# Attention phase: q and k row loads moved from the ScalarE queue to the sync queue, with the GpSimd row copies rescheduled

A Trainium2 kernel in raw Bass, reviewed for correctness before it was run.

## The reference

~~~python
import numpy as np
import jax
import jax.numpy as jnp
def _softmax(x, axis=-1):
    return jax.nn.softmax(x, axis=axis)
def _gelu(x):
    return jax.nn.gelu(x, approximate=True)
def _silu(x):
    return jax.nn.silu(x)
def _sigmoid(x):
    return jax.nn.sigmoid(x)
def _layernorm(x, axis=-1, eps=1e-05):
    m = jnp.mean(x, axis=axis, keepdims=True)
    v = jnp.var(x, axis=axis, keepdims=True)
    return (x - m) / jnp.sqrt(v + eps)
def _scatter_add(tgt, idx, src, axis=0):
    return tgt.at[idx].add(src)
def _segment_sum(src, seg, n):
    return jax.ops.segment_sum(src, seg, n)
kernel_name = 'mk_adaln_d1_jaxref_r4_66d669'
def setup_inputs(seed: int=0):
    np.random.seed(seed)
    _w = jnp.asarray
    def _L0_attn_setup():
        import jax, jax.numpy as jnp
        import numpy as np
        H = 16
        E = 256
        D = E // H
        M = 256
        EPS = 1e-12
        key = jax.random.key(seed)
        ks = jax.random.split(key, 12)
        s = 0.02
        B, S = (8, 256)
        return {'hidden_states': jax.random.normal(ks[0], (B, S, E), jnp.float32), 'Wq': jax.random.normal(ks[1], (E, E), jnp.float32) * s, 'bq': jnp.zeros((E,), jnp.float32), 'Wk': jax.random.normal(ks[2], (E, E), jnp.float32) * s, 'bk': jnp.zeros((E,), jnp.float32), 'Wv': jax.random.normal(ks[3], (E, E), jnp.float32) * s, 'bv': jnp.zeros((E,), jnp.float32), 'dist_emb': jax.random.normal(ks[4], (2 * M - 1, D), jnp.float32) * s, 'Wo': jax.random.normal(ks[5], (E, E), jnp.float32) * s, 'bo': jnp.zeros((E,), jnp.float32), 'ln_gamma': jnp.ones((E,), jnp.float32), 'ln_beta': jnp.zeros((E,), jnp.float32)}
    _L0_attn_in = _L0_attn_setup()
    def _L0_ffn_setup():
        import jax, jax.numpy as jnp
        import numpy as np
        B, T, D_IN, D_OUT = (4, 512, 256, 256)
        N_EXPERTS, N_ACTIVE = (8, 2)
        key = jax.random.key(seed)
        k1, k2, k3, k4, k5 = jax.random.split(key, 5)
        s_in = 1.0 / np.sqrt(D_IN)
        x = jax.random.normal(k1, (B, T, D_IN), dtype=jnp.float32)
        w_router = jax.random.uniform(k2, (N_EXPERTS, D_IN), jnp.float32, -s_in, s_in)
        b_router = jax.random.uniform(k3, (N_EXPERTS,), jnp.float32, -s_in, s_in)
        w_experts = jax.random.uniform(k4, (N_EXPERTS, D_OUT, D_IN), jnp.float32, -s_in, s_in)
        b_experts = jax.random.uniform(k5, (N_EXPERTS, D_OUT), jnp.float32, -s_in, s_in)
        return {'x': x, 'w_router': w_router, 'b_router': b_router, 'w_experts': w_experts, 'b_experts': b_experts}
    _L0_ffn_in = _L0_ffn_setup()
    _L0_c = _w((lambda *s: np.random.randn(*s).astype(np.float32) * 0.05)(16, 256))
    _L0_wmod = _w((lambda *s: np.random.randn(*s).astype(np.float32) * 0.05)(256, 6 * 256) * 256 ** (-0.5))
    _d = {'L0_attn_hidden_states': _L0_attn_in['hidden_states'], 'L0_attn_Wq': _L0_attn_in['Wq'], 'L0_attn_bq': _L0_attn_in['bq'], 'L0_attn_Wk': _L0_attn_in['Wk'], 'L0_attn_bk': _L0_attn_in['bk'], 'L0_attn_Wv': _L0_attn_in['Wv'], 'L0_attn_bv': _L0_attn_in['bv'], 'L0_attn_dist_emb': _L0_attn_in['dist_emb'], 'L0_attn_Wo': _L0_attn_in['Wo'], 'L0_attn_bo': _L0_attn_in['bo'], 'L0_attn_ln_gamma': _L0_attn_in['ln_gamma'], 'L0_attn_ln_beta': _L0_attn_in['ln_beta'], 'L0_ffn_w_router': _L0_ffn_in['w_router'], 'L0_ffn_b_router': _L0_ffn_in['b_router'], 'L0_ffn_w_experts': _L0_ffn_in['w_experts'], 'L0_ffn_b_experts': _L0_ffn_in['b_experts'], 'L0_c': _L0_c, 'L0_wmod': _L0_wmod}
    _x0 = _d['L0_attn_hidden_states']
    _d['L0_attn_hidden_states'] = jax.random.normal(jax.random.fold_in(jax.random.key(seed), 1), (16, 512, 256), dtype=_x0.dtype)
    del _x0
    return _d
def reference(L0_attn_hidden_states, L0_attn_Wq, L0_attn_bq, L0_attn_Wk, L0_attn_bk, L0_attn_Wv, L0_attn_bv, L0_attn_dist_emb, L0_attn_Wo, L0_attn_bo, L0_attn_ln_gamma, L0_attn_ln_beta, L0_ffn_w_router, L0_ffn_b_router, L0_ffn_w_experts, L0_ffn_b_experts, L0_c, L0_wmod):
    def _L0_attn_ref(hidden_states, Wq, bq, Wk, bk, Wv, bv, dist_emb, Wo, bo, ln_gamma, ln_beta):
        import jax, jax.numpy as jnp
        import numpy as np
        H = 16
        E = 256
        D = E // H
        M = 256
        EPS = 1e-12
        B, S, _ = hidden_states.shape
        def heads(x):
            return x.reshape(B, S, H, D).transpose(0, 2, 1, 3)
        q = heads(hidden_states @ Wq + bq)
        k = heads(hidden_states @ Wk + bk)
        v = heads(hidden_states @ Wv + bv)
        scores = jnp.einsum('bhqd,bhkd->bhqk', q, k)
        pos_l = jnp.arange(S)[:, None]
        pos_r = jnp.arange(S)[None, :]
        dist_idx = pos_l - pos_r + M - 1
        pos_emb = dist_emb[dist_idx]
        rel_q = jnp.einsum('bhld,lrd->bhlr', q, pos_emb)
        rel_k = jnp.einsum('bhrd,lrd->bhlr', k, pos_emb)
        scores = (scores + rel_q + rel_k) / jnp.sqrt(jnp.asarray(D, scores.dtype))
        probs = jax.nn.softmax(scores, axis=-1)
        ctx = jnp.einsum('bhqk,bhkd->bhqd', probs, v)
        ctx = ctx.transpose(0, 2, 1, 3).reshape(B, S, E)
        h = ctx @ Wo + bo + hidden_states
        mu = jnp.mean(h, axis=-1, keepdims=True)
        var = jnp.mean(jnp.square(h - mu), axis=-1, keepdims=True)
        out = (h - mu) * jax.lax.rsqrt(var + EPS) * ln_gamma + ln_beta
        return out
    def _L0_ffn_ref(x, w_router, b_router, w_experts, b_experts):
        import jax, jax.numpy as jnp
        import numpy as np
        B, T, D_IN, D_OUT = (4, 512, 256, 256)
        N_EXPERTS, N_ACTIVE = (8, 2)
        gamma = jax.nn.softmax(jnp.einsum('btd,ed->bte', x, w_router) + b_router, axis=-1)
        _, expert_ids = jax.lax.top_k(gamma, N_ACTIVE)
        mask = (expert_ids[..., None] == jnp.arange(N_EXPERTS)).any(axis=-2)
        y_all = jnp.einsum('btd,eod->bteo', x, w_experts) + b_experts
        y = jnp.einsum('bte,bteo->bto', mask.astype(x.dtype), y_all)
        return y
    x = L0_attn_hidden_states
    mod = (_silu(L0_c) @ L0_wmod).reshape(L0_c.shape[0], 6, 1, -1)
    sa, ca, ga, sb, cb, gb = (mod[:, 0], mod[:, 1], mod[:, 2], mod[:, 3], mod[:, 4], mod[:, 5])
    ga = (2 * (ga >= 0) - 1) * jnp.maximum(jnp.abs(ga), 0.25)
    gb = (2 * (gb >= 0) - 1) * jnp.maximum(jnp.abs(gb), 0.25)
    h = _layernorm(x, axis=-1) * (1 + ca) + sa
    x = x + ga * _L0_attn_ref(h, L0_attn_Wq, L0_attn_bq, L0_attn_Wk, L0_attn_bk, L0_attn_Wv, L0_attn_bv, L0_attn_dist_emb, L0_attn_Wo, L0_attn_bo, L0_attn_ln_gamma, L0_attn_ln_beta)
    h = _layernorm(x, axis=-1) * (1 + cb) + sb
    x = x + gb * _L0_ffn_ref(h, L0_ffn_w_router, L0_ffn_b_router, L0_ffn_w_experts, L0_ffn_b_experts)
    return x
_drawn_inputs = setup_inputs
def setup_inputs(seed=0):
    import zlib
    import numpy as np
    out = dict(_drawn_inputs(seed))
    spreads = {'L0_attn_bq': (0.0, 0.8),
     'L0_attn_bk': (0.0, 2.0),
     'L0_attn_bv': (0.0, 0.38),
     'L0_attn_bo': (0.0, 0.308),
     'L0_attn_ln_gamma': (1.0, 0.2),
     'L0_attn_ln_beta': (0.0, 0.1)}
    factors = {'L0_attn_Wq': 8.0,
     'L0_attn_Wk': 8.0,
     'L0_attn_Wv': 7.136,
     'L0_attn_dist_emb': 8.0,
     'L0_attn_Wo': 3.45,
     'L0_ffn_b_experts': 4.674}
    for name, (base, spread) in spreads.items():
        noise = np.random.default_rng([zlib.crc32(name.encode()), seed]).standard_normal(out[name].shape)
        drawn = base * np.exp(spread * noise) if base else spread * noise
        out[name] = jnp.asarray(drawn.astype(out[name].dtype))
    for name, factor in factors.items():
        out[name] = (out[name] * factor).astype(out[name].dtype)
    return out
~~~

## The kernel before

This version passed the check below.

Parts that the change does not touch are left out, as marked.

~~~python
from contextlib import ExitStack
import concourse.bass as bass
from concourse import mybir
F32 = mybir.dt.float32
BF16 = mybir.dt.bfloat16
U32 = mybir.dt.uint32
ALU = mybir.AluOpType
ACT = mybir.ActivationFunctionType
P = 128
NB, S, E = 16, 512, 256
H = 16
D = E // H
M = 256
KC = E // P
TT = S // P
NE = 8
EPS_LN = 1e-5
EPS_ATTN = 1e-12
A_PARTS = (0, 1, 2, 0, 1, 0)
B_PARTS = (0, 0, 0, 1, 1, 2)
ROWS = len(A_PARTS) * D
D_B_PARTS = (0, 0, 1, 1, 0, 2)
COPIED = 2 * D
LOADED = ((0, 0, 2 * D), (4 * D, 2 * D, D), (5 * D, 0, D))
SD = 3 * D
GB = P // H
NG = NB // GB
CW = 64
NC = S // CW
TB = 128
NT = S // TB
TAB = 2 * S
WIN = 2 * TB
RPITCH = NT * TB * TB + 1024
SA, CA1, GAG, GAB, SB, CB1, GB_ = range(7)
NMOD = 7
# ... lines 37 to 49 left out
A_RUNS, B_RUNS = rows_of(A_PARTS), rows_of(B_PARTS)
T_PAIR = 2 * D
T_Q_LOADED, T_Q_COPY = ((0, 0, T_PAIR), (4 * D, 2 * D, D), (5 * D, 0, D)), T_PAIR
T_K_LOADED, T_K_COPY = ((0, 0, T_PAIR), (2 * D, 2 * D, D), (3 * D, 0, D)), 2 * T_PAIR
def modulation(nc, ins, mod_d, tab_d):
    ctx = ExitStack()
    with ctx:
        def sb(name, shape, dt=F32):
            return ctx.enter_context(nc.sbuf_tensor(name, shape, dt))
        def sem(name):
            return ctx.enter_context(nc.semaphore(name))
# ... lines 61 to 79 left out
        pm = ctx.enter_context(nc.psum_tensor("m_psum", [NB, 3, 512], F32))
# ... lines 81 to 90 left out
        with nc.Block() as block:
            @block.sync
            def _(sp):
# ... lines 94 to 99 left out
                for row, part in enumerate(D_B_PARTS):
                    sp.dma_start(tab_d[row * D:(row + 1) * D, :], parts[:, part, :]).then_inc(stored, 16)
                sp.wait_ge(mod_done, 1)
                sp.dma_start(mod_d[:, :, :], mod[:]).then_inc(stored, 16)
                sp.wait_ge(stored, 16 * (len(D_B_PARTS) + 1))
            @block.scalar
            def _(act_e):
# ... lines 107 to 163 left out
def projections(nc, ins, mod_d, h_d, qs_d, ks_d, qf_d, v_d, nb=NB):
    ctx = ExitStack()
    with ctx:
        def sb(name, shape, dt=F32):
            return ctx.enter_context(nc.sbuf_tensor(name, shape, dt))
        def ps(name, shape):
            return ctx.enter_context(nc.psum_tensor(name, shape, F32))
        def sem(name):
            return ctx.enter_context(nc.semaphore(name))
# ... lines 173 to 220 left out
        with nc.Block() as block:
# ... lines 222 to 252 left out
            def _(pool):
                def load(pair, u):
                    b = 2 * pair + u
                    later(pool, h_done, b - 1)
# ... lines 257 to 284 left out
            def _(pe):
                pe.wait_ge(ident_done, 1)
                pe.wait_ge(w_loaded, 96)
                def turn(pair, u):
# ... lines 289 to 291 left out
                    for t in range(TT):
                        for c in range(KC):
                            last = nc.tensor.transpose(pT[:, c, t * P:(t + 1) * P], h[:, u, t, c * P:(c + 1) * P],
                                                       ident[:])
                    last.then_inc(tr_done, 1)
                def make_qk(pair, u):
                    b = 2 * pair + u
                    pe.wait_ge(hT_done, b + 1)
                    for i in range(2):
                        later(pe, q32_done, 2 * (b - 1) + i + 1)
                        for c in range(KC):
                            for k in range(KC):
                                last = nc.tensor.matmul(pQ[:, i, c, :], wqk[:, i, k, c * P:(c + 1) * P],
                                                        hT[:, u, k, :], start=(k == 0), stop=(k == KC - 1))
                        last.then_inc(qk_done, 1)
                def make_v(pair, u):
                    b = 2 * pair + u
                    later(pe, vs_done, b)
                    for t in range(TT):
                        for k in range(KC):
                            last = nc.tensor.matmul(pV[:, t, :], hT[:, u, k, t * P:(t + 1) * P], wv[:, k, :],
                                                    start=(k == 0), stop=(k == KC - 1))
                    last.then_inc(v_done, 1)
# ... lines 315 to 328 left out
            def _(act):
# ... lines 330 to 339 left out
                def split(pair, u, more=True, more_roots=True):
# ... lines 341 to 354 left out
                    for i in range(2):
                        if i == 1 and more_roots:
                            take_root(pair + 1, u)
                        act.wait_ge(rest_done, 2 * b + i + 1)
# ... lines 359 to 370 left out
            def _(dve):
                dve.wait_ge(w_loaded, 96)
                NSTEP = 7
# ... lines 374 to 426 left out
def distances(nc, tab_d, qs_d, ks_d, r_d, ng=NG):
    ctx = ExitStack()
    with ctx:
        def sb(name, shape, dt=F32):
            return ctx.enter_context(nc.sbuf_tensor(name, shape, dt))
        def sem(name):
            return ctx.enter_context(nc.semaphore(name))
        UNIT = 1024
        QL = UNIT // TB
        KR = UNIT // TB
        NU = TB * TB // UNIT
        HU = NU // 2
        LEAD = 4
        NP = 8
        LOADS = 16 * len(LOADED)
# ... lines 442 to 445 left out
        pq = [ctx.enter_context(nc.psum_tensor(f"d_pq{u}", [P, QL, TB], F32)) for u in range(2)]
        pk = [ctx.enter_context(nc.psum_tensor(f"d_pk{u}", [P, KR, TB], F32)) for u in range(2)]
# ... lines 448 to 457 left out
        NCOL = ng * NT
        NTILE = NCOL * NT
# ... lines 460 to 464 left out
        with nc.Block() as block:
            @block.gpsimd
            def _(pool):
                def load_win(col, base, lc):
                    later(pool, q_units, NU * (NT * (col - 1) + lc + 1))
                    pool.dma_start(win[lc][:], tab_d[:, bass.ds(base + lc * TB, WIN)]).then_inc(win_loaded[lc], 16)
                def load_k(col, u):
                    later(pool, k_units, NU * (NT * col - 1) + HU * (u + 1))
                    for row, stored, rows in LOADED:
                        pool.dma_start(k[u][row:row + rows, :, :].rearrange("r (b h) w -> r b (h w)", b=GB),
                                       ks_d[col // NT, (col % NT) * 2 + u][:, stored:stored + rows, :, :]
                                       .rearrange("b r h w -> r b (h w)")).then_inc(k_loaded[u], 16)
                def copy(x, loaded, uses, copied):
# ... lines 478 to 493 left out
                for tile in range(NTILE):
                    col, lc = tile // NT, tile % NT
                    more = col + 1 < NCOL
                    if lc == NT - 1 and more:
                        copy_k(col + 1, 0)
                    copy_q(tile, 1)
                    if lc == NT - 1 and more:
                        copy_k(col + 1, 1)
                    if lc == NT - 2 and more:
                        load_k(col + 1, 0)
                    if tile + 1 < NTILE:
                        copy_q(tile + 1, 0)
                    if lc == NT - 2 and more:
                        load_k(col + 1, 1)
                    if more:
                        load_win(col + 1, base(col + 1), lc)
            @block.tensor
            def _(pe):
                def q_unit(col, lc, n):
# ... lines 513 to 516 left out
                    for a in range(QL):
                        l = n * QL + a
                        rhs = bass.AP(win[lc], l + TB - 1, [[WIN, ROWS], [-1, TB]])
                        last = nc.tensor.matmul(pq[n % 2][:, a, :], q[u][:, :, l % CW], rhs, start=True, stop=True)
                    last.then_inc(q_units, 1)
                def k_unit(col, lc, n):
                    u, tile = n // HU, NT * col + lc
                    if n % HU == 0 and lc == 0:
                        pe.wait_ge(k_copied[u], col + 1)
                    if n == 0:
                        pe.wait_ge(win_loaded[lc], 16 * (col + 1))
                    later(pe, k_out, NU * tile + n - 1)
                    for a in range(KR):
                        c = n * KR + a
                        last = nc.tensor.matmul(pk[n % 2][:, a, :], k[u][:, :, c % CW],
                                                win[lc][:, TB - 1 - c:2 * TB - 1 - c], start=True, stop=True)
                    last.then_inc(k_units, 1)
                def column(col, last=False):
                    for lc in range(NT):
                        more = not (last and lc == NT - 1)
                        for n in range(NU + LEAD):
                            if n < NU:
                                q_unit(col, lc, n)
                            if n >= LEAD and more:
                                k_unit(col + (lc + 1) // NT, (lc + 1) % NT, n - LEAD)
                for n in range(NU):
# ... lines 543 to 545 left out
            def _(act):
                def load_q(col, lc, u):
                    later(act, q_units, NU * (NT * col + lc - 1) + HU * (u + 1))
                    for row, stored, rows in LOADED:
                        act.dma_start(q[u][row:row + rows, :, :].rearrange("r (b h) w -> r b (h w)", b=GB),
                                      qs_d[col // NT, 2 * lc + u][:, stored:stored + rows, :, :]
                                      .rearrange("b r h w -> r b (h w)")).then_inc(q_loaded[u], 16)
                def fill(col, lc):
                    tile = NT * col + lc
                    for n in range(NU):
# ... lines 556 to 559 left out
                        nc.scalar.activation(r[lc % 2][:, :, n * KR:(n + 1) * KR], pk[n % 2][:].rearrange("p r l -> p l r"),
                                             ACT.Copy).then_inc(k_out, 1)
                        if n % HU == HU - 1 - LEAD % HU and not (isinstance(tile, int) and tile == 0):
                            load_q(col, lc, n // HU)
                def column(col, last=False):
                    for lc in range(1, NT):
                        fill(col, lc)
                    if not last:
                        fill(col + 1, 0)
                for u in range(2):
# ... lines 570 to 584 left out
            def _(sp):
                def store(g, tile, u):
                    UP = NU // NP
                    for p in range(NP):
                        sp.wait_ge(q_added, NU * (g * NT * NT + tile) + UP * (p + 1))
                        part = TB // NP
                        to = r_d[g][tile // NT, :, bass.ds(tile % NT * TB * TB + p * part * TB, part * TB)]
                        sp.dma_start(to, r[u][:, p * part:(p + 1) * part, :].rearrange("n l r -> n (l r)")
                                     ).then_inc(r_stored[u][p], 16)
# ... lines 594 to 600 left out
def attention(nc, qf_d, ks_d, v_d, r_d, cT_d, nb=NB):
    ctx = ExitStack()
    with ctx:
        def sb(name, shape, dt=F32):
            return ctx.enter_context(nc.sbuf_tensor(name, shape, dt))
        def ps(name, shape):
            return ctx.enter_context(nc.psum_tensor(name, shape, F32))
        def sem(name):
            return ctx.enter_context(nc.semaphore(name))
        GH = 4
        CT = P // GH
        U = 2 * GH
        RR = 6
        RING = 2
        SLOTS = 2 * H
        NH, NGR = nb * H, nb * H // GH
        BG = H // GH
        GT = GH * TT
        ident = sb("t_ident", [P, P])
        qa = sb("t_qa", [ROWS, 1, SLOTS, S], BF16)
        kb = sb("t_kb", [ROWS, NC, SLOTS, CW], BF16)
        vv = sb("t_v", [P, 2, GH, TT, D])
        vx = sb("t_vx", [P, 2, GH, TT, 2, D])
        r = sb("t_r", [P, RR, NT, TT, TB])
        neg = sb("t_neg", [P, RING, TT, S])
        low = sb("t_low", [P, RING, TT])
        eT = sb("t_eT", [P, 2, GH, TT, TT, P])
        CS = 3
        cs = sb("t_cs", [P, CS, S])
        inv = sb("t_inv", [P, TT, GH])
        wide = sb("t_wide", [P, GT, CT])
        tiny = sb("t_tiny", [P, 8])
        p_s = [ps(f"t_ps{i}", [P, S]) for i in range(2)]
        p_t = [ps(f"t_pt{i}", [P, 2, TT, P]) for i in range(2)]
        p_c = ps("t_pc", [P, S])
        p_i = ps("t_pi", [P, S])
        ident_zero = sem("t_ident_zero")
        ident_done = sem("t_ident_done")
        batch_loaded = sem("t_batch_loaded")
        BATCH = 16 * (len(T_Q_LOADED) + len(T_K_LOADED))
        COPIES = (10, 11, 12, 14)
        batch_copied = sem("t_batch_copied")
        v_loaded = [sem(f"t_v_loaded{i}") for i in range(2)]
        v_copied = sem("t_v_copied")
        r_loaded = [sem(f"t_r_loaded{i}") for i in range(RR)]
        HEAD = 16 * NT
        scored = sem("t_scored")
        added = sem("t_added")
        pool_sub = sem("t_pool_sub")
        act_sub = sem("t_act_sub")
        turned = sem("t_turned")
        exped = sem("t_exped")
        weighed = sem("t_weighed")
        emptied = sem("t_emptied")
        summed = sem("t_summed")
        inverted = sem("t_inverted")
        widened = sem("t_widened")
        spread = sem("t_spread")
        scaled = sem("t_scaled")
        ctx_stored = [sem(f"t_ctx_stored{i}") for i in range(CS)]
        STORE = 16 * GH
        def rounds(engine, step_of, heads_after):
            for step in range(2):
                for j in range(U):
                    step_of(step, j)
            for step in range(2, NH // U):
                for j in range(U):
                    step_of(step, j)
            for j in range(heads_after):
                step_of(NH // U, j)
        with nc.Block() as block:
            @block.gpsimd
            def _(pool):
                nc.gpsimd.memset(vx[:], 1.0).then_inc(ident_zero, 1)
                nc.gpsimd.memset(ident[:], 0.0).then_inc(ident_zero, 1)
                pool.wait_ge(ident_zero, 2)
                nc.gpsimd.affine_select(out=ident[:], in_=ident[:], compare_op=ALU.not_equal, fill=1.0,
# ... lines 678 to 682 left out
                def copy_v(step, k):
                    G = 2 * step + k
                    pool.wait_ge(v_loaded[k], 16 * (step + 1))
                    later(pool, weighed, TT * (G - 1))
                    nc.gpsimd.tensor_copy(vx[:, k, :, :, 0, :], vv[:, k]).then_inc(v_copied, 1)
                def widen(G):
                    pool.wait_ge(inverted, G + 1)
                    later(pool, spread, G)
                    nc.gpsimd.tensor_copy(wide[:], inv[:].rearrange("p t j -> p (t j)").unsqueeze(2)
                                          .to_broadcast([P, GT, CT])).then_inc(widened, 1)
                def head(step, j):
                    n = U * step + j
                    fixed = isinstance(n, int)
                    if not fixed or n < NH:
                        for t in range(2):
                            subtract(n, j, t)
                    if j % GH == 1 and (not fixed or 2 * GH <= n):
                        widen(2 * step + j // GH - 2)
                    if j % GH == 1 and (not fixed or n < NH):
                        copy_v(step, j // GH)
                def copy_rows(b, i, subtracted):
                    heads = slice(b % 2 * H + GH * i, b % 2 * H + GH * (i + 1))
                    pool.wait_ge(batch_loaded, BATCH * (b + 1))
                    later(pool, pool_sub, subtracted)
                    nc.gpsimd.tensor_copy(
                        qa[T_Q_COPY:T_Q_COPY + T_PAIR, 0, heads, :].rearrange("r h w -> r (h w)").bitcast(F32),
                        qa[0:T_PAIR, 0, heads, :].rearrange("r h w -> r (h w)").bitcast(F32)).then_inc(batch_copied, 1)
                    pool.wait_ge(batch_copied, 2 * (BG * b + i) + 1)
                    nc.gpsimd.tensor_copy(
                        kb[T_K_COPY:T_K_COPY + T_PAIR, :, heads, :].rearrange("r c h w -> r c (h w)").bitcast(F32),
                        kb[0:T_PAIR, :, heads, :].rearrange("r c h w -> r c (h w)").bitcast(F32)).then_inc(batch_copied, 1)
                    pool.wait_ge(batch_copied, 2 * (BG * b + i) + 2)
                pool.wait_ge(ident_done, 1)
                for i in range(BG):
                    copy_rows(0, i, 0)
                for n in range(NH + GH + 2):
                    head(n // U, n % U)
                    b, j = n // H + 1, n % H
                    if b < nb and j in COPIES:
                        copy_rows(b, COPIES.index(j), 2 * (n + 1))
            @block.sync
            def _(sp):
                def load_r(g, n, j):
                    later(sp, added, TT * (n - RR + 1))
                    for c in range(NT):
                        src = r_d[g][c, n - g * P, 0:NT * TB * TB].rearrange("(p x) -> p x", x=TT * TB)
                        sp.dma_start(r[:, n % RR, c].rearrange("p t r -> p (t r)"), src).then_inc(r_loaded[n % RR], 16)
                def load_v(b, k):
                    G = BG * b + k
                    later(sp, v_copied, G - 1)
                    sp.dma_start(vv[:, k % 2].rearrange("p h t d -> p (h t d)"),
                                 v_d[b, :, k * GH:(k + 1) * GH].rearrange("p h t d -> p (h t d)")
                                 ).then_inc(v_loaded[k % 2], 16)
                def store(b, k):
                    sp.wait_ge(scaled, BG * b + k + 1)
                    G = BG * b + k
                    for j in range(GH):
                        row = (GH * k + j) * D
                        sp.dma_start(cT_d[b, row:row + D, :], cs[j * CT:j * CT + D, G % CS, :]
                                     ).then_inc(ctx_stored[G % CS], 16)
                def batch(g, pair, u):
                    b = 2 * pair + u
                    for j in range(H):
                        load_r(g, H * b + j, j)
                        k = j // GH
                        if j % GH == 0:
                            load_v(b, k)
                        if j % GH == 1 and BG * b + k >= 4:
                            store(b + (k - 4) // BG, (k - 4) % BG)
                for g in range(NG):
                    first, last = g * GB // 2, (g + 1) * GB // 2 - 1
                    for u in range(2):
                        batch(g, first, u)
                    for pair in range(first + 1, last):
                        for u in range(2):
                            batch(g, pair, u)
                    for u in range(2):
                        batch(g, last, u)
                for k in range(BG - 4, BG):
                    store(nb - 1, k)
                for i in range(CS):
                    sp.wait_ge(ctx_stored[i], STORE * ((NGR - 1 - i) // CS + 1))
            @block.tensor
            def _(pe):
                pe.wait_ge(ident_done, 1)
                def score(n, j, t):
                    later(pe, added, TT * n + t - 1)
                    lhs = qa[:, 0, n % SLOTS, :].rearrange("r (p t) -> r t p", t=TT)[:, t, :]
                    nc.tensor.matmul(p_s[t % 2][:], lhs, kb[:, :, n % SLOTS, :],
                                     start=True, stop=True).then_inc(scored, 1)
                def turn(n, j, t):
                    if t < 2:
                        pe.wait_ge(pool_sub, 2 * n + t + 1)
                    else:
                        pe.wait_ge(act_sub, 2 * n + t - 1)
                    if t % 2 == 0:
                        later(pe, exped, 2 * n + t // 2 - 1)
                    for c in range(TT):
                        last = nc.tensor.transpose(p_t[t // 2][:, t % 2, c, :],
                                                   neg[:, j % RING, t, c * P:(c + 1) * P], ident[:])
                    last.then_inc(turned, 1)
                def weigh(G, par, c):
                    if c == 0:
                        pe.wait_ge(exped, 2 * GH * (G + 1))
                        pe.wait_ge(v_copied, G + 1)
                        later(pe, emptied, G)
                    for j in range(GH):
                        last = nc.tensor.matmul(p_c[j * CT:(j + 1) * CT, :],
                                                vx[:, par, j, c].rearrange("p o d -> p (o d)"),
                                                eT[:, par, j, c].rearrange("p t q -> p (t q)"),
                                                start=(c == 0), stop=(c == TT - 1))
                    last.then_inc(weighed, 1)
                def sums(G):
                    pe.wait_ge(emptied, G + 1)
                    later(pe, scaled, G)
                    for t in range(TT):
                        last = nc.tensor.transpose(p_i[:, t * P:(t + 1) * P], cs[:, G % CS, t * P:(t + 1) * P], ident[:])
                    last.then_inc(summed, 1)
                def widen(G):
                    pe.wait_ge(widened, G + 1)
                    for t in range(TT):
                        last = nc.tensor.transpose(p_i[:, t * P:(t + 1) * P],
                                                   wide[:, t * GH:(t + 1) * GH, :].rearrange("p j w -> p (j w)"), ident[:])
                    last.then_inc(spread, 1)
                def head(step, j):
                    n = U * step + j
                    fixed = isinstance(n, int)
                    for t in range(TT):
                        k = TT * j + t
                        nxt = n + (t + 1) // TT
                        if not fixed or nxt < NH:
                            score(nxt, j + (t + 1) // TT, (t + 1) % TT)
                        if not fixed or 1 <= n <= NH:
                            turn(n - 1, j - 1, t)
                        G = 2 * step + k // GT - 1
                        if k % GT in (6, 14) and 0 <= G < NGR:
                            for c in range(2):
                                weigh(G, (k // GT - 1) % 2, (k % GT - 6) // 4 + c)
                        G = 2 * step + k // GT - 2
                        if k % GT == 4 and (not fixed or 0 <= G < NGR):
                            sums(G)
                        if k % GT == 9 and (not fixed or 0 <= G < NGR):
                            widen(G)
                pe.wait_ge(batch_copied, 2)
                score(0, 0, 0)
                def batch(b, last=False):
                    for s in range(H // U):
                        for j in range(U):
                            if j % GH == GH - 1 and not (last and s == H // U - 1 and j == U - 1):
                                pe.wait_ge(batch_copied, 2 * (BG * b + (U * s + j) // GH + 2))
                            head(H // U * b + s, j)
                batch(0)
# ... lines 835 to 840 left out
            def _(dve):
                def add(n, j, t, step):
                    dve.wait_ge(scored, TT * n + t + 1)
                    if t == 0:
                        dve.wait_ge(r_loaded[n % RR], HEAD * (n // RR + 1))
                    later(dve, turned, TT * (n - RING) + t + 1)
                    nc.vector.memset(tiny[:, t:t + 1], 0.0)
                    nc.vector.tensor_tensor_reduce(out=neg[:, j % RING, t, :].rearrange("p (c r) -> p c r", r=TB),
                                                   in0=p_s[t % 2][:].rearrange("p (c r) -> p c r", r=TB),
                                                   in1=r[:, n % RR, :, t, :], scale=-0.25,
                                                   scalar=3.0e38, op0=ALU.add, op1=ALU.min,
                                                   accum_out=low[:, j % RING, t:t + 1]).then_inc(added, 1)
# ... lines 853 to 859 left out
                def head(step, j):
                    n = U * step + j
                    fixed = isinstance(n, int)
                    for t in range(TT):
                        k = TT * j + t
                        if not fixed or n < NH:
                            add(n, j, t, step)
                        G = 2 * step + k // GT - 2
                        if k % GT == 5 and (not fixed or 0 <= G < NGR):
                            invert(G)
                        if k % GT == 11 and (not fixed or 0 <= G < NGR):
                            scale(G)
                rounds(dve, head, GH + 3)
            @block.scalar
            def _(act):
                def subtract(n, j, t):
                    act.wait_ge(added, TT * n + t + 1)
                    nc.scalar.activation(neg[:, j % RING, t, :], neg[:, j % RING, t, :], ACT.Identity,
                                         bias=low[:, j % RING, t:t + 1], scale=-1.0).then_inc(act_sub, 1)
                def exp(n, j, half, G):
                    act.wait_ge(turned, TT * n + 2 * half + 2)
                    if j % GH == 0 and half == 0:
                        later(act, weighed, TT * (G - 1))
                    to = eT[:, j // GH % 2, j % GH, :, 2 * half:2 * half + 2, :].rearrange("p c t q -> p t c q")
                    nc.scalar.activation(to, p_t[half][:], ACT.Exp, scale=(1.0 if half else -1.0)).then_inc(exped, 1)
                def empty(G):
                    act.wait_ge(weighed, TT * (G + 1))
                    later(act, ctx_stored[G % CS], STORE * (G // CS))
                    nc.scalar.activation(cs[:, G % CS, :], p_c[:], ACT.Copy).then_inc(emptied, 1)
                def head(step, j):
                    n = U * step + j
                    fixed = isinstance(n, int)
                    if not fixed or n < NH:
                        subtract(n, j, 2)
                    if not fixed or 1 <= n <= NH:
                        exp(n - 1, (j - 1) % U, 1, 2 * step + (j - 1) // GH)
                    if not fixed or n < NH:
                        subtract(n, j, 3)
                        exp(n, j, 0, 2 * step + j // GH)
                    if j % GH == GH - 1 and (not fixed or 7 <= n):
                        empty(2 * step + j // GH - 1)
                pieces = [(qa, qf_d, run) for run in T_Q_LOADED] + [(kb, ks_d, run) for run in T_K_LOADED]
                def load(b, piece):
                    u = b % 2
                    g, b8 = b // GB, b % GB
                    tensor, src, (row, stored, rows) = pieces[piece]
                    act.dma_start(tensor[row:row + rows, :, bass.ds(u * H, H), :].rearrange("r n h w -> r n (h w)"),
                                  src[g, :, b8, stored:stored + rows, :, :].rearrange("n r h w -> r n (h w)")
                                  ).then_inc(batch_loaded, 16)
                def batch(b, last=False):
                    for s in range(H // U):
                        for j in range(U):
                            head(H // U * b + s, j)
                            for piece in range(len(pieces)):
                                if 3 * piece // 2 == U * s + j and not last:
                                    if piece == 0:
                                        later(act, scored, TT * H * b)
                                    load(b + 1, piece)
                for piece in range(len(pieces)):
                    load(0, piece)
                batch(0)
                for b in range(1, nb - 1):
                    batch(b)
                batch(nb - 1, last=True)
                for j in range(GH):
                    head(NH // U, j)
def experts(nc, ins, mod_d, h_d, cT_d, out, nb=NB):
    ctx = ExitStack()
    with ctx:
        def sb(name, shape, dt=F32):
            return ctx.enter_context(nc.sbuf_tensor(name, shape, dt))
        def ps(name, shape):
            return ctx.enter_context(nc.psum_tensor(name, shape, F32))
        def sem(name):
            return ctx.enter_context(nc.semaphore(name))
        EP = NE // 2
        NV = EP - 1
        SEG = 32
        BR = 3 * SEG
        ident = sb("e_ident", [P, P])
        identb = sb("e_identb", [P, P], BF16)
        wo = sb("e_wo", [P, KC, E])
        bo = sb("e_bo", [P, E])
        wr = sb("e_wr", [P, KC, NE])
        br = sb("e_br", [P, NE])
        we = sb("e_we", [P, KC, NE * E])
        be = sb("e_be", [BR, E])
        be_rest = sb("e_be_rest", [BR, E])
        be_part = sb("e_be_part", [BR, 3, E], BF16)
        bias = sb("e_bias", [BR, E], BF16)
        number = sb("e_number", [P, NE])
        h = sb("e_h", [P, 2, TT, E])
        x = sb("e_x", [P, 2, TT, E])
        md = sb("e_mod", [P, 2, 4, E])
        gb = sb("e_gb", [P, 2, E])
        cT = sb("e_cT", [P, 2, KC, S])
# ... lines 956 to 997 left out
        NW = 16 * 4
# ... lines 999 to 1023 left out
        NY = 4
# ... lines 1025 to 1030 left out
        with nc.Block() as block:
            @block.sync
            def _(sp):
                def load(b):
                    u = b % 2
                    later(sp, attn_done, b - 1)
# ... lines 1037 to 1043 left out
                sp.dma_start(bo[:], ins["bo"].partition_broadcast(P)).then_inc(bo_loaded, 16)
                load(0)
                sp.dma_start(wr[:], ins["wr"].rearrange("(k p) n -> p k n", p=P)).then_inc(w_loaded, 16)
                sp.dma_start(br[:], ins["br"].partition_broadcast(P)).then_inc(w_loaded, 16)
# ... lines 1048 to 1050 left out
                for k in range(KC):
                    sp.dma_start(we[:, k, :], ins["we"][k * P:(k + 1) * P, :]).then_inc(w_loaded, 16)
                load(1)
                for b in range(2, nb):
                    load(b)
            @block.gpsimd
            def _(pool):
# ... lines 1058 to 1111 left out
                for u in range(2):
                    pool.wait_ge(y_stored[u], 16 * (nb // 2))
            @block.tensor
            def _(pe):
                pe.wait_ge(ident_done, 1)
                pe.wait_ge(wo_loaded, 16)
                def project(b):
# ... lines 1119 to 1121 left out
                    for t in range(TT):
                        for k in range(KC):
                            last = nc.tensor.matmul(pA[:, t, :], cT[:, u, k, t * P:(t + 1) * P], wo[:, k, :],
                                                    start=(k == 0), stop=(k == KC - 1))
                    last.then_inc(attn_done, 1)
                def turn_h2(b):
                    pe.wait_ge(h2_done, b + 1)
                    later(pe, mT_out, b)
                    for t in range(TT):
                        for c in range(KC):
                            last = nc.tensor.transpose(pT[:, c, t * P:(t + 1) * P], h2[:, t, c * P:(c + 1) * P], ident[:])
                    last.then_inc(h2_turned, 1)
                def route(b):
                    u = b % 2
                    pe.wait_ge(h2T_out, b + 1)
                    for t in range(TT):
                        for k in range(KC):
                            last = nc.tensor.matmul(pR[:, t, :], h2T[:, u, k, t * P:(t + 1) * P], wr[:, k, :],
                                                    start=(k == 0), stop=(k == KC - 1))
                    last.then_inc(routed, 1)
                def turn_mask(b):
                    pe.wait_ge(mask_done, b + 1)
                    for t in range(TT):
                        last = nc.tensor.transpose(pM[:, t, :], mask3[:, b % 2, t].rearrange("p s e -> p (s e)"), identb[:])
                    last.then_inc(mask_turned, 1)
                def biases(b):
                    pe.wait_ge(mT_out, b + 1)
                    pe.wait_ge(a_done, min(b + 2, nb))
                    for t in range(TT):
                        last = nc.tensor.matmul(pA[:, t, :], mT[:, t, :], bias[:], start=True, stop=True)
                    last.then_inc(bias_done, 1)
                def expert(b, t, first, last_n):
                    u = b % 2
                    for n in range(first, last_n):
# ... lines 1156 to 1164 left out
                        for k in range(KC):
                            last = nc.tensor.matmul(pX[n][:], h2T[:, u, k, t * P:(t + 1) * P],
                                                    we[:, k, n * 2 * E:(n + 1) * 2 * E], start=(k == 0), stop=(k == KC - 1))
                        last.then_inc(x_unit, 1)
# ... lines 1169 to 1242 left out
            def _(dve):
                NSTEP = 8
# ... lines 1245 to 1247 left out
                def split_biases():
# ... lines 1249 to 1257 left out
                    for s in range(3):
                        rows = slice(s * SEG, (s + 1) * SEG)
                        nc.vector.tensor_copy(bias[rows, :], be_part[rows, s]).then_inc(be_done, 1)
                def normalise(src, factor, term, dst, eps, b, i, free, between=lambda: None):
                    count = [0]
                    def then(instruction):
# ... lines 1264 to 1363 left out
def program(nc, ins, out):
    def scratch(name, shape, dt=F32):
        return nc.dram_tensor(name, shape, dt, kind="Internal").ap()
# ... lines 1367 to 1380 left out
def kernel(**inputs):
# ... lines 1382 to 1400 left out
    for name, array in arrays.items():
        array = np.ascontiguousarray(array)
        maps["in_" + name] = array
        ins[name] = nc.dram_tensor("in_" + name, array.shape, mybir.dt.from_np(array.dtype), kind="ExternalInput").ap()
    out = nc.dram_tensor("out_x", (NB, S, E), F32, kind="ExternalOutput").ap()
# ... lines 1406 to 1408 left out
~~~

## The change

The change takes the issue of the six row loads per batch (three into `qa`, three into `kb`) off ScalarE, which is busy with subtractions and exponentials, and gives it to the sync engine beside the loads of `r`. The loads of the next batch are spread over heads 5 to 10 of the current batch. `AHEAD = RR - 1` is chosen so that the wait inside `load_r` already covers the reuse of the slots. The GpSimd copies that complete the rows move later, to heads 12, 14, 15 and 18, so that the last one falls into the following batch.

~~~diff
--- before.py
+++ after.py
@@ -637,9 +637,10 @@
         ident_zero = sem("t_ident_zero")
         ident_done = sem("t_ident_done")
         batch_loaded = sem("t_batch_loaded")
         BATCH = 16 * (len(T_Q_LOADED) + len(T_K_LOADED))
-        COPIES = (10, 11, 12, 14)
+        COPIES = (12, 14, 15, 18)
+        AHEAD = RR - 1
         batch_copied = sem("t_batch_copied")
         v_loaded = [sem(f"t_v_loaded{i}") for i in range(2)]
         v_copied = sem("t_v_copied")
         r_loaded = [sem(f"t_r_loaded{i}") for i in range(RR)]
@@ -716,11 +717,12 @@
                 for i in range(BG):
                     copy_rows(0, i, 0)
                 for n in range(NH + GH + 2):
                     head(n // U, n % U)
-                    b, j = n // H + 1, n % H
-                    if b < nb and j in COPIES:
-                        copy_rows(b, COPIES.index(j), 2 * (n + 1))
+                    for i in range(BG):
+                        b, j = divmod(n - COPIES[i], H)
+                        if j == 0 and 0 <= b < nb - 1:
+                            copy_rows(b + 1, i, 2 * (n + 1))
             @block.sync
             def _(sp):
                 def load_r(g, n, j):
                     later(sp, added, TT * (n - RR + 1))
@@ -739,17 +741,31 @@
                     for j in range(GH):
                         row = (GH * k + j) * D
                         sp.dma_start(cT_d[b, row:row + D, :], cs[j * CT:j * CT + D, G % CS, :]
                                      ).then_inc(ctx_stored[G % CS], 16)
+                pieces = [(qa, qf_d, run) for run in T_Q_LOADED] + [(kb, ks_d, run) for run in T_K_LOADED]
+                def load_rows(b, piece):
+                    u = b % 2
+                    g, b8 = b // GB, b % GB
+                    tensor, src, (row, stored, rows) = pieces[piece]
+                    sp.dma_start(tensor[row:row + rows, :, bass.ds(u * H, H), :].rearrange("r n h w -> r n (h w)"),
+                                  src[g, :, b8, stored:stored + rows, :, :].rearrange("n r h w -> r n (h w)")
+                                  ).then_inc(batch_loaded, 16)
                 def batch(g, pair, u):
                     b = 2 * pair + u
                     for j in range(H):
                         load_r(g, H * b + j, j)
+                        if b + 1 < nb and 0 <= j - AHEAD < len(pieces):
+                            if j == AHEAD:
+                                later(sp, scored, TT * H * b)
+                            load_rows(b + 1, j - AHEAD)
                         k = j // GH
                         if j % GH == 0:
                             load_v(b, k)
                         if j % GH == 1 and BG * b + k >= 4:
                             store(b + (k - 4) // BG, (k - 4) % BG)
+                for piece in range(len(pieces)):
+                    load_rows(0, piece)
                 for g in range(NG):
                     first, last = g * GB // 2, (g + 1) * GB // 2 - 1
                     for u in range(2):
                         batch(g, first, u)
@@ -897,27 +913,12 @@
                         subtract(n, j, 3)
                         exp(n, j, 0, 2 * step + j // GH)
                     if j % GH == GH - 1 and (not fixed or 7 <= n):
                         empty(2 * step + j // GH - 1)
-                pieces = [(qa, qf_d, run) for run in T_Q_LOADED] + [(kb, ks_d, run) for run in T_K_LOADED]
-                def load(b, piece):
-                    u = b % 2
-                    g, b8 = b // GB, b % GB
-                    tensor, src, (row, stored, rows) = pieces[piece]
-                    act.dma_start(tensor[row:row + rows, :, bass.ds(u * H, H), :].rearrange("r n h w -> r n (h w)"),
-                                  src[g, :, b8, stored:stored + rows, :, :].rearrange("n r h w -> r n (h w)")
-                                  ).then_inc(batch_loaded, 16)
                 def batch(b, last=False):
                     for s in range(H // U):
                         for j in range(U):
                             head(H // U * b + s, j)
-                            for piece in range(len(pieces)):
-                                if 3 * piece // 2 == U * s + j and not last:
-                                    if piece == 0:
-                                        later(act, scored, TT * H * b)
-                                    load(b + 1, piece)
-                for piece in range(len(pieces)):
-                    load(0, piece)
                 batch(0)
                 for b in range(1, nb - 1):
                     batch(b)
                 batch(nb - 1, last=True)
~~~

## The check

The check is the build for the chip, then a run in the instruction-level simulator with its race detector on. The run must end, and the outputs must be finite and agree with the reference within bounds. The ways it can end:

A. it passes
B. a data race: two accesses to the same memory (SBUF, PSUM or DRAM) that nothing orders, a PSUM bank conflict among them
C. a semaphore race: a wait that different increments can meet, or an increment or clear that is not ordered with a wait and can change what the wait sees
D. deadlock or hang: instructions wait on each other for ever, whether the build finds the cycle, the simulator stops, or the run times out
E. NaN or inf turns up in an output or on the way
F. wrong values: finite, but they differ from the reference by more than the check allows
G. a read of memory that was never written or still holds another tile's data, or an access out of bounds
H. the build refuses the kernel: no space, an operand or instruction that the hardware rules do not allow, or a check of the builder such as low-precision accumulation
I. the chip stops the program with an error

## The review, before the run

**Slot reuse in `qa` and `kb`, b >= 1: safe.** Batch b+1 overwrites the slots of batch b-1. At j = 5, `load_r` waits for `added >= TT * (16b + 5 - 5) = 64b`, and `later(sp, scored, TT * H * b)` repeats the condition on the scores. All scores of batch b-1 are therefore done. Those scores followed that batch's copies through the PE waits on `batch_copied`.

**Copies against scores: safe.** The copies for batch b+1 run after Pool heads 16b+12, +14, +15 and +18. PE needs them at heads 16b+15, +19, +23 and +27. The new `divmod` gives `j == 0` only at those heads, and `0 <= b` rejects n = 2 for i = 3. The order of pieces is kept, so the waits `2 * (BG * b + i) + 1` and `+ 2` still match. Piece 3 writes slots of the other parity from the loads then in flight.

**Deadlock: none found.** The last load, at j = 10, needs `added >= 4 * (16b + 5)`, while Pool needs the rows after head 12 and PE at head 15. The store at j = 9 needs `scaled >= 4b - 1`, which DVE reaches in head 16b+2. The `load_v` waits refer to copies several heads back.

**Shapes, names and access patterns: safe.** The DMA patterns are the same as before, the indices are Python integers, and `pieces` is defined in the sync function. Numerics are unchanged.

**`batch_loaded`: the doubtful place.** One semaphore counts the loads of every batch. Six DMAs of 16 give `BATCH` = 96, and Pool's `copy_rows(0, i, 0)` waits for `batch_loaded >= 96`. This is sound only if no load of batch 1 can increment before batch 0 has reached 96.

In the old code, ScalarE ran `head(0, 0)` before `load(1, 0)`. That head's `subtract` waits for `added >= 3`, which needs a score. The score needs `batch_copied`, and therefore Pool's wait for 96.

The sync stream for b = 0 now runs as follows:
- It issues `load_rows(0, 0..5)` with no wait.
- `load_r` for n = 0 to 4 asks for `added >= TT * (n - 5)`, which is negative and so no wait.
- `load_v(0, 0)` and `load_v(0, 1)` ask for `v_copied >= -1` and `>= 0`, which is no wait.
- No store is issued, because `BG * b + k >= 4` is false.
- At j = 5, `load_r` asks for `added >= 4 * (5 - 6 + 1) = 0`.
- `later(sp, scored, TT * H * b)` asks for 0.
- `load_rows(1, 0)` is issued and adds 16 to `batch_loaded`.

Nothing between the six loads of batch 0 and this seventh load waits for anything. Up to 112 increments can thus be outstanding against a wait for 96. Five loads of batch 0 plus piece 0 of batch 1 can meet it, as can mixtures of partial completions. Pool could then copy rows, and release PE to score, while a batch 0 piece is still landing.

Issue on one queue does not close this. The Trainium skill's page "DMA: Bandwidth & Descriptors" says that completion is not FIFO per issuing engine, and that two DMAs in flight on one semaphore can fill each other's count. The rest of the file respects this, with `r_loaded` per ring slot, `v_loaded` per parity and `ctx_stored` per slot.

From j = 6 on, `load_r` waits for `added >= 4`, which does imply that batch 0 was loaded. For b >= 1, `scored >= 64b` implies Pool's first wait for `96 * (b + 1)`. The later repeats of that wait, for pieces 1 to 3, are no longer all ordered before the next batch's increments. That is harmless to the data, because Pool has already seen the value, but it is looser than before.

In simulated time the seventh load sits behind 24 `r` loads and two `v` loads, so the values would probably come out right. The failure should be the race detector's report on `batch_loaded`.

Least trust: the first `load_rows(b + 1, ...)` of batch 0 against Pool's wait for 96.

Chances: A 15%, B 7%, C 73%, D 2%, E 0.5%, F 1%, G 0.5%, H 0.5%, I 0.5%.

Forecast: C.

## The result

The version failed with a semaphore race.

~~~text
SemaphoreRace: SP (I-16917) increments semaphore 171:t_batch_loaded from 96 to 112 and is not ordered after Pool (I-15099)'s wait for it >= 96, which can be met by SP (I-16885) (incremented it to 16), SP (I-16886) (incremented it to 32), SP (I-16887) (incremented it to 48), SP (I-16888) (incremented it to 64), SP (I-16889) (incremented it to 80), SP (I-16890) (incremented it to 96) and also by SP (I-16886) (incremented it to 32), SP (I-16887) (incremented it to 48), SP (I-16888) (incremented it to 64), SP (I-16889) (incremented it to 80), SP (I-16890) (incremented it to 96) and this update: on hardware the wait may pass after either.
~~~

## The repair

A later version passed the same check. Against the failing version:

~~~diff
--- before.py
+++ after.py
@@ -630,19 +630,19 @@
         inv = sb("t_inv", [P, TT, GH])
         wide = sb("t_wide", [P, GT, CT])
         tiny = sb("t_tiny", [P, 8])
         p_s = [ps(f"t_ps{i}", [P, S]) for i in range(2)]
         p_t = [ps(f"t_pt{i}", [P, 2, TT, P]) for i in range(2)]
         p_c = ps("t_pc", [P, S])
         p_i = ps("t_pi", [P, S])
         ident_zero = sem("t_ident_zero")
         ident_done = sem("t_ident_done")
-        batch_loaded = sem("t_batch_loaded")
+        batch_loaded = [sem(f"t_batch_loaded{u}") for u in range(2)]
         BATCH = 16 * (len(T_Q_LOADED) + len(T_K_LOADED))
         COPIES = (12, 14, 15, 18)
         AHEAD = RR - 1
         batch_copied = sem("t_batch_copied")
         v_loaded = [sem(f"t_v_loaded{i}") for i in range(2)]
         v_copied = sem("t_v_copied")
         r_loaded = [sem(f"t_r_loaded{i}") for i in range(RR)]
         HEAD = 16 * NT
         scored = sem("t_scored")
@@ -697,19 +697,19 @@
                     if not fixed or n < NH:
                         for t in range(2):
                             subtract(n, j, t)
                     if j % GH == 1 and (not fixed or 2 * GH <= n):
                         widen(2 * step + j // GH - 2)
                     if j % GH == 1 and (not fixed or n < NH):
                         copy_v(step, j // GH)
                 def copy_rows(b, i, subtracted):
                     heads = slice(b % 2 * H + GH * i, b % 2 * H + GH * (i + 1))
-                    pool.wait_ge(batch_loaded, BATCH * (b + 1))
+                    pool.wait_ge(batch_loaded[b % 2], BATCH * (b // 2 + 1))
                     later(pool, pool_sub, subtracted)
                     nc.gpsimd.tensor_copy(
                         qa[T_Q_COPY:T_Q_COPY + T_PAIR, 0, heads, :].rearrange("r h w -> r (h w)").bitcast(F32),
                         qa[0:T_PAIR, 0, heads, :].rearrange("r h w -> r (h w)").bitcast(F32)).then_inc(batch_copied, 1)
                     pool.wait_ge(batch_copied, 2 * (BG * b + i) + 1)
                     nc.gpsimd.tensor_copy(
                         kb[T_K_COPY:T_K_COPY + T_PAIR, :, heads, :].rearrange("r c h w -> r c (h w)").bitcast(F32),
                         kb[0:T_PAIR, :, heads, :].rearrange("r c h w -> r c (h w)").bitcast(F32)).then_inc(batch_copied, 1)
                     pool.wait_ge(batch_copied, 2 * (BG * b + i) + 2)
@@ -743,19 +743,19 @@
                         sp.dma_start(cT_d[b, row:row + D, :], cs[j * CT:j * CT + D, G % CS, :]
                                      ).then_inc(ctx_stored[G % CS], 16)
                 pieces = [(qa, qf_d, run) for run in T_Q_LOADED] + [(kb, ks_d, run) for run in T_K_LOADED]
                 def load_rows(b, piece):
                     u = b % 2
                     g, b8 = b // GB, b % GB
                     tensor, src, (row, stored, rows) = pieces[piece]
                     sp.dma_start(tensor[row:row + rows, :, bass.ds(u * H, H), :].rearrange("r n h w -> r n (h w)"),
                                   src[g, :, b8, stored:stored + rows, :, :].rearrange("n r h w -> r n (h w)")
-                                  ).then_inc(batch_loaded, 16)
+                                  ).then_inc(batch_loaded[u], 16)
                 def batch(g, pair, u):
                     b = 2 * pair + u
                     for j in range(H):
                         load_r(g, H * b + j, j)
                         if b + 1 < nb and 0 <= j - AHEAD < len(pieces):
                             if j == AHEAD:
                                 later(sp, scored, TT * H * b)
                             load_rows(b + 1, j - AHEAD)
                         k = j // GH
~~~

## Why

**The lines.** Every batch's row loads end in `.then_inc(batch_loaded, 16)`, and Pool waits with `pool.wait_ge(batch_loaded, BATCH * (b + 1))`. With three runs for q and three for k, `BATCH` is 96, so batch 0 is awaited as `>= 96`. The change moved the loads to SP. It issues batch 1's first load at `j == AHEAD`, which is j = 5.

**The order of events.** SP issues `load_rows(0, piece)` for six pieces, then enters batch 0. Up to batch 1's first load it meets no effective wait:
- `load_r` asks for `added >= TT * (n - RR + 1)`, which is 4 * (n - 5): negative for n = 0 to 4 and 0 for n = 5.
- `load_v` asks for `v_copied >= G - 1`, which is -1 and then 0.
- `later(sp, scored, TT * H * b)` asks for 0.
- No store is issued for b = 0.

The instruction numbers agree. The six loads are I-16885 to I-16890. Six heads of four `r` loads plus two `v` loads make 26 DMAs, I-16891 to I-16916. The next is I-16917, the update that the tool names, so it is `load_rows(1, 0)`.

That update takes the semaphore from 96 to 112 and is not ordered after Pool's wait. The tool gives two sets that reach 96: all six loads of batch 0, or I-16886 to I-16890 together with I-16917. With a mixture of partial completions of these seven loads, a piece of batch 0 need not have landed when the wait passes.

**Why the earlier version passed.** ScalarE issued the loads, and `load(1, 0)` came after `head(0, 0)` in its stream. The `exp` in that head waits for `turned >= 2`. PE's turns wait for `pool_sub`, and Pool subtracts only after its four calls `copy_rows(0, i, 0)`. Every Pool wait for batch 0 therefore preceded the first load of batch 1. Moving the issue to SP dropped that chain.

**The repair.** All three edited lines belong together: the list of two semaphores, the wait `pool.wait_ge(batch_loaded[b % 2], BATCH * (b // 2 + 1))`, and the increment on `batch_loaded[u]`. Batch 1 now counts on the other semaphore and cannot help to meet batch 0's 96.

The next increments on `batch_loaded[0]` are batch 2's, issued in batch 1 after SP waits for `scored >= 64`. Those scores include heads 12 to 15 of batch 0. PE computes them after its wait before head 11, `batch_copied >= 2 * (0 + 2 + 2) = 8`, and that value is reached only after all four of Pool's `copy_rows` calls for batch 0 have passed their waits. In general, batch b+2's loads wait for `scored >= 64 * (b + 1)`, which needs `batch_copied >= 8b + 8`. All four waits of batch b thus precede the next use of their semaphore.

This is a cure and not a silencing, since each count that Pool waits for can now be met by one set of loads only. The schedule (`COPIES`, `AHEAD`, SP as issuer) stays as in the failing version and passes, so the check finds nothing wrong in it once the semaphores are split.

**Not settled.** This is the only report shown. Whether the checker would also object to Pool's repeated waits for pieces 1 to 3, which later loads on the single semaphore did not all follow, is not shown. Nor is it shown whether the values came out right in that run.

## On a chip

Yes, it could do harm: Pool could copy, and PE could score, rows of batch 0 that have not all landed, because `batch_copied` is PE's only guard on them, and the result could be wrong values without an error. This rests on the code and on the Trainium skill's page "DMA: Bandwidth & Descriptors", which says that completion is not first-in, first-out per issuing engine and records stale reads when two in-flight DMAs share a semaphore. How often it would happen behind the 26 DMAs in between is not shown, and no chip run was made.

## The review in hindsight

The forecast was right, and the named place was the one reported. The deciding step was to put numbers into each wait between `load_rows(0, 5)` and `load_rows(1, 0)`. It found that all were zero or negative: "Nothing between the six loads of batch 0 and this seventh load waits for anything." The mixture it described, five loads of batch 0 plus piece 0 of batch 1, is the tool's second set.

There is one gap. For the old code the review gave the chain through `subtract` and `added >= 3`, which covers only Pool's first wait for 96. The stronger chain is in the same head: `exp` waits for `turned`, which needs `pool_sub`, and Pool subtracts only after all four `copy_rows` calls of batch 0. Following it would have shown more exactly what the move to SP lost.

The remark that the values would probably come out right in the simulator is still unconfirmed.

## What to carry to other kernels

When DMA issue moves from one engine to another, list what the old engine had waited for before each issue; waits inside its unrelated work may have been the only thing separating one batch's increments from the next. Evaluate every wait on the new engine for the first trips, where an expression such as `TT * (n - RR + 1)` is zero or negative and orders nothing. If a later batch's DMA can be issued before the consumer has passed its wait for the earlier one, give each buffer in flight its own semaphore, because order on one queue does not order completions, and check that the next increments on each semaphore come after every wait for its earlier count.
